# A change to a kernel

A Trainium2 kernel in raw Bass. Each change is traced through the code before it is run; then its result is given, and at the end why.

## The inputs

The reference program's inputs, by name, type and shape:

~~~text
L0_attn_data: float32 [8, 256, 512]
L0_attn_weight: float32 [512, 512]
L0_attn_mask: int32 [512, 512]
L0_ffn_W: float32 [512, 512]
L0_ffn_bias: float32 [512]
L0_ffn_A: float32 [16, 16, 512]
L0_ffn_Bf: float32 [16, 512, 16]
L0_ffn_coeffs: float32 [16]
L0_ffn_scales: float32 [16]
L1_attn_Wq_down: float32 [512, 64]
L1_attn_Wq_up: float32 [64, 512]
L1_attn_Wq_rope: float32 [512, 8192]
L1_attn_Wkv_down: float32 [512, 64]
L1_attn_Wk_up: float32 [64, 512]
L1_attn_Wv_up: float32 [64, 512]
L1_attn_Wk_rope: float32 [512, 64]
L1_attn_Wo: float32 [512, 512]
L1_ffn_w_gate_up: float32 [2752, 512]
L1_ffn_w_down: float32 [512, 1376]
~~~

## The kernel

This version passes the check below. Parts that the changes do not touch are left out, as marked.

~~~python
import concourse.bass as bass
from concourse import mybir
from contextlib import ExitStack
F32 = mybir.dt.float32
F32R = mybir.dt.float32r
I32 = mybir.dt.int32
ALU = mybir.AluOpType
ACT = mybir.ActivationFunctionType
AXX = mybir.AxisListType.X
P = 128
TOK, D = 2048, 512
NT = TOK // P
G = 4
GT = NT // G
GW = GT * P
DC = D // P
S = 256
# ... lines 18 to 20 left out
NI = -(-I_FF // P)
PW = 3 * D // 2
CW = 3 * D
L0_AT = 8 * CW
H = 128
HD, ROPE = 4, 64
# ... lines 27 to 29 left out
EX = 3 * HD
# ... lines 31 to 33 left out
def split_products(nc, out, hi_w, lo_w, hi_x, lo_x, first, last):
    nc.tensor.matmul(out, hi_w, hi_x, start=first, stop=False)
    nc.tensor.matmul(out, lo_w, hi_x, start=False, stop=False)
    return nc.tensor.matmul(out, hi_w, lo_x, start=False, stop=last)
def build(nc, x, wT, mwT, maskT, a_er, b_er, coef, scal, bias, ffw, wdown, wqu, wku, wvu, wrope, wo, out):
    ctx = ExitStack()
    with ctx:
        def sem(name):
            return ctx.enter_context(nc.semaphore(name))
        def sbuf(stack, name, shape, dt):
            return stack.enter_context(nc.sbuf_tensor(name, shape, dt))
        x_mid = nc.dram_tensor("x_mid", (NT, P, D), F32).ap()
        exq = nc.dram_tensor("exq", (H, EX, TOK), F32).ap()
        exk = nc.dram_tensor("exk", (H, EX, TOK), F32).ap()
        att = nc.dram_tensor("att", (H, HD + 1, TOK), F32).ap()
        psum = ctx.enter_context(nc.psum_tensor("psum", [P, 8 * 512], F32))
        def bank(n):
            return psum[:, 512 * n:512 * n + 512]
# ... lines 52 to 60 left out
        WH = sbuf(set_a, "WH", [P, NI * CW], F32R)
        WL = sbuf(set_a, "WL", [P, NI * CW], F32R)
# ... lines 63 to 77 left out
        XTH = sbuf(set_a, "XTH", [P, DC, GW], F32R)
        XTL = sbuf(set_a, "XTL", [P, DC, GW], F32R)
        HH = sbuf(set_a, "HH", [P, 2, GW], F32R)
        HL = sbuf(set_a, "HL", [P, 2, GW], F32R)
        XN = sbuf(set_a, "XN", [P, 2, D], F32)
        RAW = sbuf(set_a, "RAW", [P, 2, CW // 2], F32)
        spread = sbuf(set_a, "spread", [P, DC, P], F32)
        SG = sbuf(set_a, "SG", [P, GW], F32)
        HF = sbuf(set_a, "HF", [P, GW], F32)
        set_a.close()
        set_b = ExitStack()
        XAH = sbuf(set_b, "XAH", [P, DC, TOK], F32R)
        XAL = sbuf(set_b, "XAL", [P, DC, TOK], F32R)
        K1 = sbuf(set_b, "K1", [P, 2, TOK], F32R)
        K2 = sbuf(set_b, "K2", [P, TOK], F32R)
        X1 = sbuf(set_b, "X1", [P, G, 2, GW], F32R)
        X2 = sbuf(set_b, "X2", [P, G, 2, GW], F32R)
        WRH = sbuf(set_b, "WRH", [P, 2, DC * P], F32R)
        WRL = sbuf(set_b, "WRL", [P, 2, DC * P], F32R)
        NM = sbuf(set_b, "NM", [8, 2, P], F32R)
        PB = sbuf(set_b, "PB", [P, 2, 4 * 512], F32)
        WRAW = sbuf(set_b, "WRAW", [P, 2, DC * P], F32)
        VST = sbuf(set_b, "VST", [P, NT, 2, 32], F32)
        VA = sbuf(set_b, "VA", [P, NT, D], F32)
# ... lines 102 to 112 stand in the diff
        b_el = X1[:, 2:4, :, :].rearrange("p a b n -> p (a b) n")
        set_b.close()
        x_loaded, setup_loaded, setup_done = sem("x_loaded"), sem("setup_loaded"), sem("setup_done")
        wts = dict((n, sem(n)) for n in ("w_ready", "b_ready", "cnt_ready", "cnt_sum", "keep_ready", "upd_done",
                                         "weff_done", "mw_done", "wh_done", "bias_bc", "ident0", "ident_done",
                                         "consts_done"))
        def half(W, n):
            return W[:, L0_AT + n * DC * D:L0_AT + (n + 1) * DC * D]
        with nc.Block() as block:
            @block.sync
            def _(sp):
                for dst, src in ((s_coef[:, :], coef), (s_scal[:, :], scal), (s_b[:, :, :], b_er),
                                 (s_a[:, :, :], a_er), (s_wT[:, :], wT), (s_bias[:, :], bias),
                                 (s_mask[:, :], maskT), (s_mw[:, :], mwT)):
                    sp.dma_start(dst, src).then_inc(setup_loaded, 16)
                for g in range(G):
                    sp.dma_start(X[:, GT * g:GT * (g + 1), :],
                                 x[GT * g:GT * (g + 1)].rearrange("t p d -> p t d")).then_inc(x_loaded, 16)
            @block.gpsimd
            def _(pool):
                nc.gpsimd.memset(ident[:, :], 0.0).then_inc(wts["ident0"], 1)
                pool.wait_ge(wts["ident0"], 1)
                nc.gpsimd.affine_select(out=ident[:, :], in_=ident[:, :], compare_op=ALU.not_equal, fill=1.0, base=0,
                                        pattern=[[-1, P]], channel_multiplier=1).then_inc(wts["ident_done"], 1)
            @block.vector
            def _(dve):
# ... lines 139 to 144 left out
                nc.vector.tensor_tensor(s_coef[:, :], s_coef[:, :], s_scal[:, :], ALU.mult).then_inc(wts["w_ready"], 1)
                dve.wait_ge(wts["w_ready"], 1)
                for k in range(2):
                    nc.vector.tensor_scalar(s_b[:, k, :], s_b[:, k, :], s_coef[:, k:k + 1], None,
                                            ALU.mult).then_inc(wts["b_ready"], 1)
# ... lines 150 to 152 left out
                nc.vector.tensor_scalar(bias_half[:, :], bank(5), 0.5, None, ALU.mult).then_inc(setup_done, 1)
# ... lines 154 to 158 left out
                nc.vector.tensor_tensor(m3, m3, s_keep[:, :].unsqueeze(2).broadcast_to([P, DC * D // MB, MB]),
                                        ALU.mult).then_inc(wts["mw_done"], 1)
# ... lines 161 to 165 left out
                nc.vector.tensor_tensor(half(WL, 1), s_mw[:, :], half(WH, 1), ALU.subtract).then_inc(setup_done, 1)
                dve.wait_ge(wts["wh_done"], 2)
                nc.vector.tensor_tensor(half(WL, 0), s_wT[:, :], half(WH, 0), ALU.subtract).then_inc(setup_done, 1)
            @block.scalar
            def _(act):
                act.wait_ge(wts["mw_done"], 1)
                nc.scalar.copy(half(WH, 1), s_mw[:, :]).then_inc(wts["wh_done"], 1)
                act.wait_ge(wts["weff_done"], DC)
                nc.scalar.copy(half(WH, 0), s_wT[:, :]).then_inc(wts["wh_done"], 1)
            @block.tensor
            def _(pe):
                pe.wait_ge(setup_loaded, 8 * 16)
                pe.wait_ge(wts["consts_done"], 2 + P // MB)
                nc.tensor.matmul(bank(5), s_ones[:, :], s_bias[:, :], start=True, stop=True).then_inc(wts["bias_bc"], 1)
                pe.wait_ge(wts["cnt_ready"], 1)
                nc.tensor.matmul(bank(4)[:, 0:DC * D // MB], s_bd[:, :], s_cnt[:, :], start=True,
                                 stop=True).then_inc(wts["cnt_sum"], 1)
                pe.wait_ge(wts["b_ready"], 2)
                for c in range(DC):
                    for k in range(2):
                        last = nc.tensor.matmul(bank(c), s_a[:, k, P * c:P * (c + 1)], s_b[:, k, :], start=(k == 0),
                                                stop=(k == 1))
                    last.then_inc(wts["upd_done"], 1)
# ... lines 189 to 195 left out
        def moments(dve, s, n, srcs):
            for t in range(GT):
                nc.vector.bn_stats(stat[:, t, :], srcs[t]).then_inc(s["stat_step"], 1)
            dve.wait_ge(s["stat_step"], n * (2 * GT) + GT)
            dve.sem_inc(s["waited"], 1)
            for t in range(GT):
                nc.vector.bn_aggr(mv[:, t, :], stat[:, t, :]).then_inc(s["stat_step"], 1)
            dve.wait_ge(s["stat_step"], n * (2 * GT) + 2 * GT)
            nc.vector.tensor_scalar(veps[:, :], mv[:, :, 1], EPS, None, ALU.add).then_inc(s["var"], 1)
        def offsets(dve, s, n):
            dve.wait_ge(s["rstd"], n + 1)
            nc.vector.scalar_tensor_tensor(out=nbias[:, :], in0=mv[:, :, 0], scalar=-1.0, in1=rstd[:, :],
                                           op0=ALU.mult, op1=ALU.mult).then_inc(s["stats"], 1)
        def inverse_root(pool, s, n):
            pool.wait_ge(s["var"], n + 1)
            if n > 0:
                pool.wait_ge(s["normed"], GT * n)
            nc.gpsimd.tensor_tensor(rstd[:, :], veps[:, :], minus_half[:, :], ALU.pow).then_inc(s["rstd"], 1)
        def normalise(act, s, n, group, t, src, dst, wait_slot):
            act.wait_ge(s["stats"], group + 1)
            if wait_slot:
                act.wait_ge(s["transposed"], n - 1)
            nc.scalar.activation(dst, src, ACT.Identity, bias=nbias[:, t:t + 1],
                                 scale=rstd[:, t:t + 1]).then_inc(s["normed"], 1)
        def transpose(pe, s, n, t, src, wait_bank):
            pe.wait_ge(s["normed"], n + 1)
            if wait_bank is not None:
                pe.wait_ge(s["low"], wait_bank)
            for c in range(DC):
                last = nc.tensor.transpose(tp_bank(t)[:, P * c:P * (c + 1)], src[:, P * c:P * (c + 1)], ident[:, :])
            last.then_inc(s["transposed"], 1)
        def chunks(ap):
            return ap.rearrange("p (c n) -> p c n", c=DC)
        def high_half(act, s, n, t, dst):
            act.wait_ge(s["transposed"], n + 1)
            nc.scalar.copy(dst, chunks(tp_bank(t))).then_inc(s["high"], 1)
        def low_half(dve, s, m, t, dst, high):
            dve.wait_ge(s["high"], m + 1)
            nc.vector.tensor_tensor(dst, chunks(tp_bank(t)), high, ALU.subtract).then_inc(s["low"], 1)
# ... lines 235 to 238 left out
        def linear_pe(pe, s, m, w):
            def product(t):
# ... lines 241 to 243 left out
                for c in range(DC):
                    wh, wl = (half(W, w)[:, D * c:D * (c + 1)] for W in (WH, WL))
                    last = split_products(nc, bank(t), XTH[:, c, P * t:P * (t + 1)], XTL[:, c, P * t:P * (t + 1)], wh,
# ... lines 247 to 280 left out
        def gate_up(pe, s, m, g, i):
# ... lines 282 to 286 left out
            for k in range(2):
                for c in range(DC):
                    a = i * CW + k * D + c * P
                    last = split_products(nc, bank(4 + 2 * (i % 2) + k), WH[:, a:a + P], WL[:, a:a + P], XTH[:, c, :],
                                          XTL[:, c, :], c == 0, c == DC - 1)
            last.then_inc(s["gate_up"], 1)
        def down(pe, s, m, g, i, wait_banks):
# ... lines 294 to 297 left out
            for t in range(GT):
                hh, hl = (W[:, i % 2, P * t:P * (t + 1)] for W in (HH, HL))
                last = split_products(nc, bank(t), hh, hl, WH[:, a:a + D], WL[:, a:a + D], i == 0, i == NI - 1)
# ... lines 301 to 335 left out
        def ffn_dve(dve, s, m, g, ln, n, T, T_next, ahead, prior):
            for i in range(NI):
# ... lines 338 to 350 left out
                nc.vector.tensor_tensor(HL[:, i % 2, :], HF[:, :], HH[:, i % 2, :],
                                        ALU.subtract).then_inc(s["hidden_low"], 1)
            order = [("low", 0), ("low", 1), ("res", 0), ("res", 1), ("res", 2), ("low", 2), ("low", 3), ("res", 3)]
            for what, t in order:
                if what == "low" and ahead:
                    low_half(dve, s, m + (t + 4), t, xt(XTL, t), xt(XTH, t))
                elif what == "res":
                    dve.wait_ge(s["products"], m + (t + 1))
# ... lines 359 to 361 left out
        def load_pieces(sp, s, todo, raw_in):
            for n, (src, _, width, _) in enumerate(todo):
                if n >= 2:
                    sp.wait_ge(s["raw_read"], n - 1)
                sp.dma_start(RAW[:, n % 2, 0:width], src).then_inc(raw_in[n % 2], 16)
        def split_piece(pool, s, raw_in, n, piece):
            _, a, width, chunk = piece
            raw = RAW[:, n % 2, 0:width]
            pool.wait_ge(raw_in[n % 2], 16 * (n // 2 + 1))
            nc.gpsimd.tensor_scalar(WH[:, a:a + width], raw, 1.0, 1.0, ALU.mult, ALU.mult).then_inc(s["raw_high"], 1)
            pool.wait_ge(s["raw_high"], n + 1)
            nc.gpsimd.tensor_tensor(WL[:, a:a + width], raw, WH[:, a:a + width], ALU.subtract).then_inc(s["raw_read"], 1)
# ... lines 374 to 379 left out
        LAYERS = (0, 1, 0)
        FF0 = len(LAYERS) * NT
        LG = len(LAYERS) * G
        with nc.Block() as block:
            @block.sync
            def _(sp):
                load_pieces(sp, sa, todo, raw_in)
                for g in range(G):
                    sp.wait_ge(sa["residual"], FF0 + GT * (g + 1))
                    sp.dma_start(x_mid[GT * g:GT * (g + 1)].rearrange("t p d -> p t d"),
                                 X[:, GT * g:GT * (g + 1), :]).then_inc(sa["stored"], 16)
                sp.wait_ge(sa["stored"], 16 * G)
            @block.gpsimd
            def _(pool):
                inverse_root(pool, sa, 0)
                for n in range(LG):
                    inverse_root(pool, sa, n + 1)
                    if n * CW < L0_AT:
                        for k in (2 * n, 2 * n + 1):
                            split_piece(pool, sa, raw_in, k, todo[k])
                pool.wait_ge(sa["products"], FF0)
                for k in range(2 * L0_AT // CW, len(todo)):
                    split_piece(pool, sa, raw_in, k, todo[k])
                for n in range(LG + 1, LG + G):
                    inverse_root(pool, sa, n)
            @block.tensor
            def _(pe):
                for t in range(GT):
                    transpose(pe, sa, t, t, XN[:, t % 2, :], None)
                for layer, w in enumerate(LAYERS):
                    m0 = layer * NT
                    if layer == 0:
                        linear_pe(pe, sa, 0, w)
                    with pe.Fori(int(layer == 0), G) as g:
                        linear_pe(pe, sa, g * GT + m0, w)
                with pe.Fori(0, G - 1) as g:
                    ffn_pe(pe, sa, g * GT + FF0, g, g * GT + (FF0 + GT), True)
                ffn_pe(pe, sa, FF0 + NT - GT, G - 1, 0, False)
            @block.scalar
            def _(act):
                for t in range(GT):
                    normalise(act, sa, t, 0, t, X[:, t, :], XN[:, t % 2, :], t >= 2)
                    high_half(act, sa, t, t, xt(XTH, t))
                for layer, w in enumerate(LAYERS):
                    m0 = layer * NT
                    with act.Fori(0, G) as g:
                        linear_act(act, sa, g * GT + m0, g + G * layer, (g + 1) % G * GT)
                with act.Fori(0, G - 1) as g:
                    ffn_act(act, sa, g * GT + FF0, g, g * GT + (FF0 + GT), g + (LG + 1), g * GT + GT, True)
                ffn_act(act, sa, FF0 + NT - GT, G - 1, 0, 0, 0, False)
            @block.vector
            def _(dve):
# ... lines 432 to 440 left out
                for layer, w in enumerate(LAYERS):
                    m0, last = layer * NT, layer == len(LAYERS) - 1
                    bias_at = None if w else (layer // 2) * NT
                    with dve.Fori(0, G - int(last)) as g:
                        linear_dve(dve, sa, g * GT + m0, g + G * layer, g * GT, (g + 2) % G * GT,
                                   None if bias_at is None else g * GT + bias_at)
                    if last:
                        linear_dve(dve, sa, m0 + NT - GT, G * layer + G - 1, NT - GT, None, bias_at + NT - GT)
                with dve.Fori(0, G - 1) as g:
                    ffn_dve(dve, sa, g * GT + FF0, g, g * GT + (FF0 + GT), g + (LG + 1), g * GT, g * GT + GT, True,
                            g * GT + (FF0 + 2 * GT - NT))
                ffn_dve(dve, sa, FF0 + NT - GT, G - 1, 0, 0, NT - GT, 0, False, 0)
        sb = dense_sems("b_")
        sp1 = dict((n, sem("p_" + n)) for n in ("w_loaded", "wd_high", "wd_low", "c_ps", "k_ps", "c_sb", "k_high",
                                                "k_low", "ex_ps", "ex_high", "ex_low", "v_copied"))
        x_in = [sem(f"x_in{n}") for n in range(2)]
        ex_stored = [sem(f"ex_stored{n}") for n in range(4)]
# ... lines 458 to 597 stand in the diff
        ex_in = [sem(f"m_ex_in{n}") for n in range(G)]
        row_in = [sem(f"m_row_in{n}") for n in range(2)]
        sums_out = [sem(f"m_sums_out{n}") for n in range(G)]
        TURN = 8
        TURNS = UNITS // TURN
        ST = (psum[:, 0:1024], psum[:, 1024:2048])
        MX = (bank(4), bank(5))
        QR = bank(6)
        AUX = bank(7)
        PVO, TR = AUX[:, 0:S], AUX[0:8, S:S + P]
        def active(i, k, lag):
# ... lines 609 to 611 left out
        def wait_unit(eng, s, i, k, lag, per, off):
            if active(i, k, lag):
                eng.wait_ge(s, count(i, k, lag, per, off))
        def wait_dma(eng, sems, i, k, lag, per):
            n = len(sems)
            if active(i, k, lag):
                eng.wait_ge(sems[(k - lag) % n], i * (TURN // n * per) + ((k - lag) // n + 1) * per)
# ... lines 619 to 630 left out
        def sync_step(sp, i, k):
            tg, pair = k % G, i * 2 + k // G
            if active(i, k, 0):
                if tg == 0 and more_pairs(i, k):
                    sp.wait_ge(m["wr_low"], i * 2 + (k // G + 1))
                    sp.dma_start(WRAW[:, (k // G + 1) % 2, :], wrope[bass.ds(i * 2 + (k // G + 1), 1)].rearrange(
                        "a p n -> p (a n)")).then_inc(m["wraw_loaded"], 16)
                wait_unit(sp, m["scores"], i, k, 4, 2, 2)
# ... lines 639 to 645 left out
            if active(i, k, 2):
                wait_unit(sp, m["neg_max"], i, k, 2, 1, 1)
# ... lines 648 to 650 left out
            if active(i, k, 4):
                wait_unit(sp, m["pv_out"], i, k, 4, 1, 1)
                p4, t4 = (i * 2 + (k - 4) // G), (k - 4) % G
                for j in range(4):
                    h, b = j // 2, j % 2
                    c0 = GW * t4 + S * b
                    sp.dma_start(att[bass.ds(p4 * 2 + h, 1), :, c0:c0 + S],
                                 OSB[32 * j:32 * j + HD + 1, k % G, :]).then_inc(sums_out[k % G], 16)
# ... lines 659 to 670 left out
        def split_rope(pool, i, k, w, n):
            pool.wait_ge(m["wraw_loaded"], (n + 1) * 16)
            if not isinstance(i, int) or TURN * i + k > 0:
                pool.wait_ge(m["q_ps"], count(i, k, 0, 1, 0))
            pool.sem_inc(m["waited"], 1)
            nc.gpsimd.tensor_scalar(WRH[:, w, :], WRAW[:, w, :], 1.0, 1.0, ALU.mult,
                                    ALU.mult).then_inc(m["wr_high"], 1)
            pool.wait_ge(m["wr_high"], n + 1)
            nc.gpsimd.tensor_tensor(WRL[:, w, :], WRAW[:, w, :], WRH[:, w, :], ALU.subtract).then_inc(m["wr_low"], 1)
        def pe_step(pe, i, k):
            tg, w = k % G, k // G
            def maxima(j):
# ... lines 683 to 686 left out
                for q in range(2):
                    last = nc.tensor.matmul(MX[j % 2][:, S * q:S * (q + 1)],
                                            X1[0:KM, t1, h, S * b + P * q:S * b + P * (q + 1)],
                                            K1[0:KM, h, GW * t1 + S * b:GW * t1 + S * (b + 1)], start=True, stop=True)
                last.then_inc(m["mx_ps"], 1)
            def queries(cs):
                for c in cs:
                    a = P * c
                    last = split_products(nc, QR, WRH[:, w, a:a + P], WRL[:, w, a:a + P],
# ... lines 696 to 718 left out
            if active(i, k, 3):
# ... lines 720 to 722 left out
                for h in range(2):
                    wait_unit(pe, m["exps"], i, k, 4, 2, h + 1)
                    for b in range(2):
                        for kt in range(2):
# ... lines 727 to 731 left out
                            last = nc.tensor.matmul(o, K2[:, ks], X2[:, t3, h, qs], start=False, stop=True)
                    last.then_inc(m["scores"], 1)
            if active(i, k, 4):
# ... lines 735 to 739 left out
                for kt in range(2):
                    for j in range(4):
                        h, b = j // 2, j % 2
                        last = nc.tensor.matmul(PVO[32 * j:32 * (j + 1), :], VST[:, GT * t4 + 2 * b + kt, h, :],
                                                PB[:, k % 2, 512 * j + S * kt:512 * j + S * (kt + 1)], start=(kt == 0),
                                                stop=(kt == 1))
                last.then_inc(m["pv"], 1)
        def act_step(act, i, k):
# ... lines 748 to 752 left out
            if active(i, k, 0):
# ... lines 754 to 756 left out
                nc.scalar.copy(X2[ROPE:P, tg, 0, :], QR[0:ROPE, :]).then_inc(m["q_high1"], 1)
                nc.scalar.copy(X1[0:ROPE, tg, 1, :], QR[ROPE:P, :])
                nc.scalar.copy(X2[ROPE:P, tg, 1, :], QR[ROPE:P, :]).then_inc(m["q_high"], 1)
# ... lines 760 to 765 left out
        def dve_step(dve, i, k):
# ... lines 767 to 774 left out
            if active(i, k, 0):
                wait_unit(dve, m["q_high1"], i, k, 0, 1, 1)
                nc.vector.tensor_tensor(X2[0:ROPE, tg, 0, :], QR[0:ROPE, :], X1[0:ROPE, tg, 0, :], ALU.subtract)
                wait_unit(dve, m["q_high"], i, k, 0, 1, 1)
                nc.vector.tensor_tensor(X2[0:ROPE, tg, 1, :], QR[ROPE:P, :], X2[ROPE:P, tg, 1, :],
                                        ALU.subtract).then_inc(m["q_low"], 1)
            if active(i, k, 4):
                wait_unit(dve, m["pv"], i, k, 4, 1, 1)
                wait_dma(dve, sums_out, i, k, 8, 64)
                nc.vector.tensor_copy(OSB[:, k % G, :], PVO).then_inc(m["pv_out"], 1)
        with nc.Block() as block:
# ... lines 786 to 812 stand in the diff
        wo_cols = [(0, PW), (PW, 2 * PW), (2 * PW, DC * D)]
        ctodo = [(wo[:, a:b], L0_AT + a, b - a, None) for a, b in wo_cols]
        NWO = len(ctodo)
        ctodo += [p for i in range(NI) for p in pieces(i)]
        NUM = (XN[:, 0, :], XN[:, 1, :], SG[:, :])
        DEN = (bias_half[:, :], HF[:, :])
        o = dict((n, sem("o_" + n)) for n in ("zeros", "spread", "recip", "factor", "quotient"))
        num_in = [sem(f"o_num_in{n}") for n in range(3)]
        den_in = [sem(f"o_den_in{n}") for n in range(2)]
        def ot(W, Z, g):
            return Z[:, :, :] if g % 2 == 0 else half(W, 1).rearrange("p (c n) -> p c n", c=DC)
        with nc.Block() as block:
            @block.sync
            def _(sp):
                load_pieces(sp, sc, ctodo, craw_in)
                for g in range(G):
                    sp.wait_ge(sc["residual"], NT + GT * (g + 1))
                    sp.dma_start(out[GT * g:GT * (g + 1)].rearrange("t p d -> p t d"),
                                 X[:, GT * g:GT * (g + 1), :]).then_inc(sc["stored"], 16)
                sp.wait_ge(sc["stored"], 16 * G)
            @block.gpsimd
            def _(pool):
                nc.gpsimd.memset(spread[:, :, :], 0.0).then_inc(o["zeros"], 1)
                pool.wait_ge(o["zeros"], 1)
                for c in range(DC):
                    v = spread[:, c, :].rearrange("p (h d) -> p h d", d=HD)
                    nc.gpsimd.affine_select(out=v, in_=v, compare_op=ALU.not_equal, fill=1.0, base=-c * P // HD,
                                            pattern=[[-1, P // HD], [0, HD]],
                                            channel_multiplier=1).then_inc(o["spread"], 1)
                for k, piece in enumerate(ctodo):
                    if k == NWO + 12:
                        inverse_root(pool, sc, 0)
                    if k == NWO + 2 * L0_AT // CW:
                        pool.wait_ge(sc["products"], NT)
                    split_piece(pool, sc, craw_in, k, piece)
                for n in range(1, G):
                    inverse_root(pool, sc, n)
            @block.tensor
            def _(pe):
                def factors(g):
                    pe.wait_ge(o["recip"], g + 1)
                    for c in range(DC):
                        n = DC * g + c
                        if n >= GT:
                            pe.wait_ge(o["quotient"], n - GT + 1)
                        nc.tensor.matmul(bank(4 + c), spread[:, c, :], DEN[g % 2], start=True,
                                         stop=True).then_inc(o["factor"], 1)
                pe.wait_ge(o["spread"], DC)
                factors(0)
                pe.wait_ge(sc["raw_read"], NWO)
# ... lines 863 to 873 stand in the diff
                                                  c == DC - 1)
                        last.then_inc(sc["products"], 1)
                for t in range(GT):
                    transpose(pe, sc, t, t, XN[:, t % 2, :], None)
                with pe.Fori(0, G - 1) as g:
                    ffn_pe(pe, sc, g * GT + NT, g, g * GT + GT, True)
                ffn_pe(pe, sc, 2 * NT - GT, G - 1, 0, False)
            @block.scalar
            def _(act):
                def load_den(g):
                    if g >= 2:
                        act.wait_ge(o["factor"], DC * (g - 1))
                    act.dma_start(DEN[g % 2], att[:, HD, GW * g:GW * (g + 1)]).then_inc(den_in[g % 2], 16)
                def load_num(n):
                    g, c = n // DC, n % DC
                    if n >= 3:
                        act.wait_ge(sc["low"], n - 2)
                    act.dma_start(NUM[n % 3], att[32 * c:32 * (c + 1), 0:HD, GW * g:GW * (g + 1)]
                                  ).then_inc(num_in[n % 3], 16)
# ... lines 893 to 896 left out
                for g in range(G):
                    act.dma_start(X[:, GT * g:GT * (g + 1), :], x_mid[GT * g:GT * (g + 1)].rearrange("t p d -> p t d")
                                  ).then_inc(sc["loaded"], 16)
                for n in range(G * DC):
# ... lines 901 to 903 left out
                    act.wait_ge(o["quotient"], n + 1)
                    if g >= 2:
                        act.wait_ge(sc["products"], GT * (g - 1))
                    nc.scalar.copy(ot(WH, XTH, g)[:, c, :], NUM[n % 3]).then_inc(sc["high"], 1)
                    if 1 <= n and n + 2 < G * DC:
                        load_num(n + 2)
                for t in range(GT):
                    normalise(act, sc, t, 0, t, X[:, t, :], XN[:, t % 2, :], t >= 2)
                    high_half(act, sc, t, t, xt(XTH, t))
                with act.Fori(0, G - 1) as g:
                    ffn_act(act, sc, g * GT + NT, g, g * GT + GT, g + 1, g * GT + GT, True)
                ffn_act(act, sc, 2 * NT - GT, G - 1, 0, 0, 0, False)
            @block.vector
            def _(dve):
                def invert(g):
                    dve.wait_ge(den_in[g % 2], 16 * (g // 2 + 1))
                    nc.vector.reciprocal(DEN[g % 2], DEN[g % 2]).then_inc(o["recip"], 1)
# ... lines 921 to 937 stand in the diff
                        add_projection(g - 1, c)
                add_projection(G - 1, 0)
                add_projection(G - 1, 1)
                dve.wait_ge(sc["residual"], GT)
                moments(dve, sc, 0, [X[:, t, :] for t in range(GT)])
                offsets(dve, sc, 0)
                add_projection(G - 1, 2)
                add_projection(G - 1, 3)
                for t in range(GT):
                    low_half(dve, sc, NT + t, t, xt(XTL, t), xt(XTH, t))
                with dve.Fori(0, G - 1) as g:
                    ffn_dve(dve, sc, g * GT + NT, g, g * GT + GT, g + 1, g * GT, g * GT + GT, True, g * GT + 2 * GT)
                ffn_dve(dve, sc, 2 * NT - GT, G - 1, 0, 0, NT - GT, 0, False, 0)
_ORDER = ("x", "wT", "mwT", "maskT", "a_er", "b_er", "coef", "scal", "bias", "ffw", "wdown", "wqu", "wku", "wvu",
          "wrope", "wo")
def kernel(**inputs):
# ... lines 954 to 958 left out
    def rows(w):
# ... lines 960 to 998 left out
~~~

## The check

Each version is built for the chip and then run in the instruction-level simulator with its race detector on. The run must end, and the outputs must be finite and agree with the reference within bounds. A version can fail by a data race, a semaphore race, a deadlock, NaN or inf, wrong values, a read of memory that it has not written, or a refusal by the build. The simulator fills memory that was never written with NaN and refuses most reads of bytes that still belong to an earlier tile.

## Change 1, to the kernel above

~~~diff
--- before.py
+++ after.py
@@ -102,11 +102,11 @@
         OSB = sbuf(set_b, "OSB", [P, G, S], F32)
         WUP = sbuf(set_b, "WUP", [P, 2, D], F32)
         MXS = sbuf(set_b, "MXS", [P, 2, 8], F32)
+        b_xn = sbuf(set_b, "b_xn", [P, 2, D], F32)
+        b_wdh = sbuf(set_b, "b_wdh", [P, DC, 2 * P], F32R)
+        b_wdl = sbuf(set_b, "b_wdl", [P, DC, 2 * P], F32R)
         b_x = PB[:, :, :].rearrange("p a (t d) -> p a t d", t=GT)
-        b_xn = WRAW
         b_wd = VST[:, :, :, :].rearrange("p a b c -> p (a b c)")
-        b_wdh = WRH[:, :, :].rearrange("p a (b n) -> p (a b) n", n=2 * P)
-        b_wdl = WRL[:, :, :].rearrange("p a (b n) -> p (a b) n", n=2 * P)
         b_c = OSB[:, 0:2, :].rearrange("p a b -> p (a b)")
         b_kt = X2[:, 0, 0, :]
         b_eh = X1[:, 0:2, :, :].rearrange("p a b n -> p (a b) n")
@@ -458,140 +458,136 @@
         NEX = 2 * DC
         NOUT = NEX + GT
         NSLOT = 4
+        def all_stored(eng):
+            for n in range(NSLOT):
+                eng.wait_ge(ex_stored[n], 16 * 3 * NEX * G // NSLOT)
         def ex_bank(n):
             return bank((2 + n) % 4)
-        with nc.Block() as block:
-            @block.gpsimd
-            def _(pool):
-                for g in range(G):
-                    inverse_root(pool, sb, g)
-            @block.sync
-            def _(sp):
-                def load_x(g):
-                    if g >= 2:
-                        sp.wait_ge(sb["normed"], GT * (g - 1))
-                    sp.dma_start(b_x[:, g % 2, :, :], x_mid[GT * g:GT * (g + 1)].rearrange("t p d -> p t d")
-                                 ).then_inc(x_in[g % 2], 16)
-                load_x(0)
-                for dst, src in ((b_wd, wdown), (WUP[0:ROPE, 0, :], wqu), (WUP[ROPE:P, 0, :], wku),
-                                 (WUP[ROPE:P, 1, :], wvu)):
-                    sp.dma_start(dst, src).then_inc(sp1["w_loaded"], 16)
-                load_x(1)
-                for g in range(G):
-                    if g + 2 < G:
-                        load_x(g + 2)
-                    for n in range(NEX):
-                        c, eh, el = n % DC, b_eh[:, n % NSLOT, :], b_el[:, n % NSLOT, :]
-                        ex, rows = (exq, ((0, eh), (1, eh), (2, el))) if n < DC else (exk, ((0, eh), (2, eh), (1, el)))
-                        for r, src in rows:
-                            sp.wait_ge(sp1["ex_high" if src is eh else "ex_low"], NEX * g + n + 1)
-                            sp.dma_start(ex[32 * c:32 * (c + 1), HD * r:HD * (r + 1), GW * g:GW * (g + 1)],
-                                         src.bitcast(F32)).then_inc(ex_stored[n % NSLOT], 16)
-                for n in range(NSLOT):
-                    sp.wait_ge(ex_stored[n], 16 * 3 * NEX * G // NSLOT)
-            @block.vector
-            def _(dve):
-                def x_moments(g):
-                    dve.wait_ge(x_in[g % 2], 16 * (g // 2 + 1))
-                    moments(dve, sb, g, [b_x[:, g % 2, t, :] for t in range(GT)])
-                def x_low(n):
-                    low_half(dve, sb, n, n % GT, XAL[:, :, P * n:P * (n + 1)], XAH[:, :, P * n:P * (n + 1)])
-                x_moments(0)
-                offsets(dve, sb, 0)
-                dve.wait_ge(sp1["wd_high"], 1)
-                nc.vector.tensor_tensor(b_wdl, b_wd.rearrange("p (c n) -> p c n", c=DC), b_wdh,
-                                        ALU.subtract).then_inc(sp1["wd_low"], 1)
-                x_moments(1)
-                for n in range(GT):
-                    x_low(n)
-                for g in range(G):
-                    dve.wait_ge(sp1["k_high"], g + 1)
-                    nc.vector.tensor_tensor(K2[ROPE:P, GW * g:GW * (g + 1)], bank(1)[ROPE:P, :], b_kt[ROPE:P, :],
-                                            ALU.subtract).then_inc(sp1["k_low"], 1)
+        def project_pool(pool):
+            for g in range(G):
+                inverse_root(pool, sb, g)
+        def project_sync(sp):
+            def load_x(g):
+                if g >= 2:
+                    sp.wait_ge(sb["normed"], GT * (g - 1))
+                sp.dma_start(b_x[:, g % 2, :, :], x_mid[GT * g:GT * (g + 1)].rearrange("t p d -> p t d")
+                             ).then_inc(x_in[g % 2], 16)
+            load_x(0)
+            for dst, src in ((b_wd, wdown), (WUP[0:ROPE, 0, :], wqu), (WUP[ROPE:P, 0, :], wku),
+                             (WUP[ROPE:P, 1, :], wvu)):
+                sp.dma_start(dst, src).then_inc(sp1["w_loaded"], 16)
+            load_x(1)
+            for g in range(G):
+                if g + 2 < G:
+                    load_x(g + 2)
+                for n in range(NEX):
+                    c, eh, el = n % DC, b_eh[:, n % NSLOT, :], b_el[:, n % NSLOT, :]
+                    ex, rows = (exq, ((0, eh), (1, eh), (2, el))) if n < DC else (exk, ((0, eh), (2, eh), (1, el)))
+                    for r, src in rows:
+                        sp.wait_ge(sp1["ex_high" if src is eh else "ex_low"], NEX * g + n + 1)
+                        sp.dma_start(ex[32 * c:32 * (c + 1), HD * r:HD * (r + 1), GW * g:GW * (g + 1)],
+                                     src.bitcast(F32)).then_inc(ex_stored[n % NSLOT], 16)
+            all_stored(sp)
+        def project_dve(dve):
+            def x_moments(g):
+                dve.wait_ge(x_in[g % 2], 16 * (g // 2 + 1))
+                moments(dve, sb, g, [b_x[:, g % 2, t, :] for t in range(GT)])
+            def x_low(n):
+                low_half(dve, sb, n, n % GT, XAL[:, :, P * n:P * (n + 1)], XAH[:, :, P * n:P * (n + 1)])
+            x_moments(0)
+            offsets(dve, sb, 0)
+            dve.wait_ge(sp1["wd_high"], 1)
+            nc.vector.tensor_tensor(b_wdl[:, :, :], b_wd.rearrange("p (c n) -> p c n", c=DC), b_wdh[:, :, :],
+                                    ALU.subtract).then_inc(sp1["wd_low"], 1)
+            x_moments(1)
+            for n in range(GT):
+                x_low(n)
+            for g in range(G):
+                dve.wait_ge(sp1["k_high"], g + 1)
+                nc.vector.tensor_tensor(K2[ROPE:P, GW * g:GW * (g + 1)], bank(1)[ROPE:P, :], b_kt[ROPE:P, :],
+                                        ALU.subtract).then_inc(sp1["k_low"], 1)
+                if g + 1 < G:
+                    dve.wait_ge(sb["normed"], GT * (g + 1))
+                    offsets(dve, sb, g + 1)
+                for n in range(NEX):
+                    k = NEX * g + n
+                    dve.wait_ge(sp1["ex_high"], k + 1)
+                    if k >= NSLOT:
+                        dve.wait_ge(ex_stored[n % NSLOT], 48 * (k // NSLOT))
+                    nc.vector.tensor_tensor(b_el[:, n % NSLOT, :], ex_bank(n), b_eh[:, n % NSLOT, :],
+                                            ALU.subtract).then_inc(sp1["ex_low"], 1)
+                    if n % 2 and g + 1 < G:
+                        x_low(GT * (g + 1) + n // 2)
+                if g + 2 < G:
+                    x_moments(g + 2)
+        def project_act(act):
+            def x_normalise(n):
+                normalise(act, sb, n, n // GT, n % GT, b_x[:, n // GT % 2, n % GT, :], b_xn[:, n % 2, :], n >= 2)
+            def x_high(n):
+                high_half(act, sb, n, n % GT, XAH[:, :, P * n:P * (n + 1)])
+            act.wait_ge(sp1["w_loaded"], 16 * 4)
+            nc.scalar.copy(b_wdh[:, :, :], b_wd.rearrange("p (c n) -> p c n", c=DC)).then_inc(sp1["wd_high"], 1)
+            for n in range(GT):
+                x_normalise(n)
+                x_high(n)
+            for g in range(G):
+                at = slice(GW * g, GW * (g + 1))
+                act.wait_ge(sp1["c_ps"], g + 1)
+                nc.scalar.copy(b_c, bank(0)).then_inc(sp1["c_sb"], 1)
+                act.wait_ge(sp1["k_ps"], g + 1)
+                if g > 0:
+                    act.wait_ge(sp1["k_low"], g)
+                nc.scalar.copy(b_kt[ROPE:P, :], bank(1)[ROPE:P, :])
+                nc.scalar.copy(K2[0:ROPE, at], bank(1)[0:ROPE, :])
+                nc.scalar.copy(K1[0:ROPE, 0, at], bank(1)[0:ROPE, :])
+                nc.scalar.copy(K1[0:ROPE, 1, at], bank(1)[0:ROPE, :]).then_inc(sp1["k_high"], 1)
+                for n in range(NEX):
+                    k = NEX * g + n
+                    act.wait_ge(sp1["ex_ps"], NOUT * g + n + 1)
+                    if k >= NSLOT:
+                        act.wait_ge(ex_stored[n % NSLOT], 48 * (k // NSLOT))
+                    nc.scalar.copy(b_eh[:, n % NSLOT, :], ex_bank(n)).then_inc(sp1["ex_high"], 1)
                     if g + 1 < G:
-                        dve.wait_ge(sb["normed"], GT * (g + 1))
-                        offsets(dve, sb, g + 1)
-                    for n in range(NEX):
-                        k = NEX * g + n
-                        dve.wait_ge(sp1["ex_high"], k + 1)
-                        if k >= NSLOT:
-                            dve.wait_ge(ex_stored[n % NSLOT], 48 * (k // NSLOT))
-                        nc.vector.tensor_tensor(b_el[:, n % NSLOT, :], ex_bank(n), b_eh[:, n % NSLOT, :],
-                                                ALU.subtract).then_inc(sp1["ex_low"], 1)
-                        if n % 2 and g + 1 < G:
-                            x_low(GT * (g + 1) + n // 2)
-                    if g + 2 < G:
-                        x_moments(g + 2)
-            @block.scalar
-            def _(act):
-                def x_normalise(n):
-                    normalise(act, sb, n, n // GT, n % GT, b_x[:, n // GT % 2, n % GT, :], b_xn[:, n % 2, :], n >= 2)
-                def x_high(n):
-                    high_half(act, sb, n, n % GT, XAH[:, :, P * n:P * (n + 1)])
-                act.wait_ge(sp1["w_loaded"], 16 * 4)
-                nc.scalar.copy(b_wdh, b_wd.rearrange("p (c n) -> p c n", c=DC)).then_inc(sp1["wd_high"], 1)
-                for n in range(GT):
-                    x_normalise(n)
-                    x_high(n)
-                for g in range(G):
-                    at = slice(GW * g, GW * (g + 1))
-                    act.wait_ge(sp1["c_ps"], g + 1)
-                    nc.scalar.copy(b_c, bank(0)).then_inc(sp1["c_sb"], 1)
-                    act.wait_ge(sp1["k_ps"], g + 1)
-                    if g > 0:
-                        act.wait_ge(sp1["k_low"], g)
-                    nc.scalar.copy(b_kt[ROPE:P, :], bank(1)[ROPE:P, :])
-                    nc.scalar.copy(K2[0:ROPE, at], bank(1)[0:ROPE, :])
-                    nc.scalar.copy(K1[0:ROPE, 0, at], bank(1)[0:ROPE, :])
-                    nc.scalar.copy(K1[0:ROPE, 1, at], bank(1)[0:ROPE, :]).then_inc(sp1["k_high"], 1)
-                    for n in range(NEX):
-                        k = NEX * g + n
-                        act.wait_ge(sp1["ex_ps"], NOUT * g + n + 1)
-                        if k >= NSLOT:
-                            act.wait_ge(ex_stored[n % NSLOT], 48 * (k // NSLOT))
-                        nc.scalar.copy(b_eh[:, n % NSLOT, :], ex_bank(n)).then_inc(sp1["ex_high"], 1)
-                        if g + 1 < G:
-                            if n % 2:
-                                x_high(GT * (g + 1) + n // 2)
-                            else:
-                                x_normalise(GT * (g + 1) + n // 2)
-                    for t in range(GT):
-                        act.wait_ge(sp1["ex_ps"], NOUT * g + NEX + t + 1)
-                        nc.scalar.copy(VA[:, GT * g + t, :], ex_bank(NEX + t)).then_inc(sp1["v_copied"], 1)
-            @block.tensor
-            def _(pe):
-                def x_transpose(n):
-                    transpose(pe, sb, n, n % GT, b_xn[:, n % 2, :], n - 3 if n >= GT else None)
-                for n in range(GT):
-                    x_transpose(n)
-                for g in range(G):
-                    at = slice(GW * g, GW * (g + 1))
-                    pe.wait_ge(sb["low"], GT * (g + 1))
-                    pe.wait_ge(sp1["wd_low"], 1)
-                    if g > 0:
-                        pe.wait_ge(sp1["v_copied"], GT * g)
-                    for k, signal in ((0, "c_ps"), (1, "k_ps")):
-                        for c in range(DC):
-                            last = split_products(nc, bank(k), b_wdh[:, c, P * k:P * (k + 1)],
-                                                  b_wdl[:, c, P * k:P * (k + 1)], XAH[:, c, at], XAL[:, c, at],
-                                                  c == 0, c == DC - 1)
-                        last.then_inc(sp1[signal], 1)
-                    pe.wait_ge(sp1["c_sb"], g + 1)
-                    for n in range(NOUT):
-                        if n == 2:
-                            pe.wait_ge(sp1["k_low"], g + 1)
-                        if n >= NSLOT:
-                            pe.wait_ge(sp1["ex_low"], NEX * g + n - NSLOT + 1)
-                        c = n % DC
-                        if n < DC:
-                            w, r = WUP[0:ROPE, 0, P * c:P * (c + 1)], b_c[0:ROPE, :]
-                        elif n < NEX:
-                            w, r = WUP[ROPE:P, 0, P * c:P * (c + 1)], b_c[ROPE:P, :]
+                        if n % 2:
+                            x_high(GT * (g + 1) + n // 2)
                         else:
-                            w, r = b_c[ROPE:P, P * (n - NEX):P * (n - NEX + 1)], WUP[ROPE:P, 1, :]
-                        nc.tensor.matmul(ex_bank(n), w, r, start=True, stop=True).then_inc(sp1["ex_ps"], 1)
-                        if n % 2 and n < NEX and g + 1 < G:
-                            x_transpose(GT * (g + 1) + n // 2)
+                            x_normalise(GT * (g + 1) + n // 2)
+                for t in range(GT):
+                    act.wait_ge(sp1["ex_ps"], NOUT * g + NEX + t + 1)
+                    nc.scalar.copy(VA[:, GT * g + t, :], ex_bank(NEX + t)).then_inc(sp1["v_copied"], 1)
+        def project_pe(pe):
+            def x_transpose(n):
+                transpose(pe, sb, n, n % GT, b_xn[:, n % 2, :], n - 3 if n >= GT else None)
+            for n in range(GT):
+                x_transpose(n)
+            for g in range(G):
+                at = slice(GW * g, GW * (g + 1))
+                pe.wait_ge(sb["low"], GT * (g + 1))
+                pe.wait_ge(sp1["wd_low"], 1)
+                if g > 0:
+                    pe.wait_ge(sp1["v_copied"], GT * g)
+                for k, signal in ((0, "c_ps"), (1, "k_ps")):
+                    for c in range(DC):
+                        last = split_products(nc, bank(k), b_wdh[:, c, P * k:P * (k + 1)],
+                                              b_wdl[:, c, P * k:P * (k + 1)], XAH[:, c, at], XAL[:, c, at],
+                                              c == 0, c == DC - 1)
+                    last.then_inc(sp1[signal], 1)
+                pe.wait_ge(sp1["c_sb"], g + 1)
+                for n in range(NOUT):
+                    if n == 2:
+                        pe.wait_ge(sp1["k_low"], g + 1)
+                    if n >= NSLOT:
+                        pe.wait_ge(sp1["ex_low"], NEX * g + n - NSLOT + 1)
+                    c = n % DC
+                    if n < DC:
+                        w, r = WUP[0:ROPE, 0, P * c:P * (c + 1)], b_c[0:ROPE, :]
+                    elif n < NEX:
+                        w, r = WUP[ROPE:P, 0, P * c:P * (c + 1)], b_c[ROPE:P, :]
+                    else:
+                        w, r = b_c[ROPE:P, P * (n - NEX):P * (n - NEX + 1)], WUP[ROPE:P, 1, :]
+                    nc.tensor.matmul(ex_bank(n), w, r, start=True, stop=True).then_inc(sp1["ex_ps"], 1)
+                    if n % 2 and n < NEX and g + 1 < G:
+                        x_transpose(GT * (g + 1) + n // 2)
         m = dict((n, sem("m_" + n)) for n in (
             "ones", "vst_init", "wraw_loaded", "wr_high", "wr_low", "q_ps", "q_high1", "q_high", "q_low", "mx_ps", "maxed", "max_t",
             "neg_max", "waited", "scores", "exps", "vst", "pv", "pv_out"))
@@ -786,27 +782,38 @@
             @block.sync
             def _(sp):
                 sp.dma_start(WRAW[:, 0, :], wrope[0]).then_inc(m["wraw_loaded"], 16)
+                project_sync(sp)
                 sp.wait_ge(m["ones"], 1)
                 steps(sp, sync_step)
                 for n in range(G):
                     sp.wait_ge(sums_out[n], 64 * UNITS // G)
             @block.gpsimd
             def _(pool):
+                split_rope(pool, 0, 0, 0, 0)
+                pool.wait_ge(sp1["wd_low"], 1)
                 nc.gpsimd.memset(VST[:, :, :, :], 0.0).then_inc(m["vst_init"], 1)
                 pool.wait_ge(m["vst_init"], 1)
                 nc.gpsimd.memset(VST[:, :, :, HD:HD + 1], 1.0).then_inc(m["vst_init"], 1)
+                project_pool(pool)
                 pool.wait_ge(m["vst_init"], 2)
-                split_rope(pool, 0, 0, 0, 0)
+                pool.wait_ge(sp1["v_copied"], NT)
                 steps(pool, pool_step)
             @block.vector
             def _(dve):
                 nc.vector.memset(K1[ROPE:96, :, :].bitcast(F32), 1.0).then_inc(m["ones"], 1)
+                project_dve(dve)
                 steps(dve, dve_step)
             @block.scalar
             def _(act):
+                project_act(act)
+                all_stored(act)
                 steps(act, act_step)
             @block.tensor
             def _(pe):
+                project_pe(pe)
+                pe.wait_ge(sp1["v_copied"], NT)
+                pe.wait_ge(sp1["ex_low"], NEX * G)
+                pe.wait_ge(sb["low"], NT)
                 steps(pe, pe_step)
         sc = dense_sems("c_")
         craw_in = [sem(f"c_raw_in{n}") for n in range(2)]
@@ -863,11 +870,12 @@
                 for g in range(G):
                     if g + 1 < G:
                         factors(g + 1)
-                    pe.wait_ge(sc["low"], DC * (g + 1))
                     for t in range(GT):
                         if g > 0:
                             pe.wait_ge(sc["residual"], GT * (g - 1) + t + 1)
                         for c in range(DC):
+                            if t == 0:
+                                pe.wait_ge(sc["low"], DC * g + c + 1)
                             wh, wl = (half(W, 0)[:, D * c:D * (c + 1)] for W in (WH, WL))
                             last = split_products(nc, bank(t), ot(WH, XTH, g)[:, c, P * t:P * (t + 1)],
                                                   ot(WL, XTL, g)[:, c, P * t:P * (t + 1)], wh, wl, c == 0,
@@ -921,17 +929,27 @@
                 def add_projection(g, t):
                     dve.wait_ge(sc["products"], GT * g + t + 1)
                     residual(sc, t, GT * g, 1.0, sc["residual"])
+                def divide(n):
+                    dve.wait_ge(o["factor"], n + 1)
+                    dve.wait_ge(num_in[n % 3], 16 * (n // 3 + 1))
+                    nc.vector.tensor_tensor(NUM[n % 3], NUM[n % 3], bank(4 + n % DC),
+                                            ALU.mult).then_inc(o["quotient"], 1)
+                def quotient_low(n):
+                    g, c = n // DC, n % DC
+                    dve.wait_ge(sc["high"], n + 1)
+                    if g >= 2:
+                        dve.wait_ge(sc["products"], GT * (g - 1))
+                    nc.vector.tensor_tensor(ot(WL, XTL, g)[:, c, :], NUM[n % 3], ot(WH, XTH, g)[:, c, :],
+                                            ALU.subtract).then_inc(sc["low"], 1)
                 invert(0)
+                divide(0)
                 for n in range(G * DC):
                     g, c = n // DC, n % DC
-                    if c == 0 and g + 1 < G:
+                    if n + 1 < G * DC:
+                        divide(n + 1)
+                    quotient_low(n)
+                    if c == 1 and g + 1 < G:
                         invert(g + 1)
-                    dve.wait_ge(o["factor"], n + 1)
-                    dve.wait_ge(num_in[n % 3], 16 * (n // 3 + 1))
-                    nc.vector.tensor_tensor(NUM[n % 3], NUM[n % 3], bank(4 + c), ALU.mult).then_inc(o["quotient"], 1)
-                    dve.wait_ge(sc["high"], n + 1)
-                    nc.vector.tensor_tensor(ot(WL, XTL, g)[:, c, :], NUM[n % 3], ot(WH, XTH, g)[:, c, :],
-                                            ALU.subtract).then_inc(sc["low"], 1)
                     if n == DC:
                         dve.wait_ge(sc["loaded"], 16 * G)
                     if g > 0:
~~~

### Trace

1. Hunks in order.
   - Allocation: `b_xn` [P,2,512], `b_wdh` and `b_wdl` [P,4,256] become own tensors; they no longer alias `WRAW`, `WRH`, `WRL`. `b_x` on `PB`, `b_wd` on `VST`, `b_c` on `OSB`, `b_kt` on `X2` and `b_eh`/`b_el` on `X1` remain aliases.
   - Projection: its own `nc.Block()` is removed; the bodies become `project_pool`, `project_sync`, `project_dve`, `project_act`, `project_pe`. `all_stored(eng)` is new and covers the four `ex_stored` semaphores.
   - Attention block: each engine calls its `project_*` before `steps`. Pool gains waits on `sp1["wd_low"]` and `sp1["v_copied"]`, and `split_rope` moves to the front. ACT gains `all_stored`; PE gains three waits.
   - Last block, PE: one wait on `sc["low"]` for 4(g+1) becomes one per `c` at `t == 0`.
   - Last block, DVE: `divide` and `quotient_low` are separate, `divide(n + 1)` runs before `quotient_low(n)`, and `invert(g + 1)` moves to `c == 1`.

2. Space. The three new tensors are 4096 B each per partition, 12288 B. XAH, XAL and VA are 98304; K1, X1, X2 and PB are 65536; K2 is 8192; WRH, WRL, WRAW, VST, OSB and WUP are 24576; NM is 1024 and MXS 64. That is 197696 before and 209984 after. The Trainium skill's SBUF page gives about 208 KiB usable, so about 2,800 B remain for what lives outside `set_b`. X cannot be among it: 197696 + 32768 would already exceed the limit in the earlier version. Identity is 512 B and the statistics tiles are small. The remaining allocations are left out, so the total cannot be formed; nothing printed shows an overflow.

3. New aliases. Does the early WRAW load damage projection data? `WRAW` is written by `sp.dma_start(WRAW[:, 0, :], wrope[0])`, while the normalised rows now go to the separate `b_xn`. `split_rope(pool, 0, 0, 0, 0)` writes `WRH`/`WRL` slot 0 after `wraw_loaded` reaches 16, while projection uses `b_wdh`/`b_wdl`. The separate names close it. With i=0 and k=0 the `q_ps` wait inside `split_rope` is skipped, so Pool passes this call with only the WRAW DMA behind it.

4. VST against `b_wd`. Pool's memset of `VST` overwrites `b_wd`. Its readers are ACT's copy (`wd_high`) and DVE's subtraction (`wd_low`), and the latter first waits `wd_high` 1. So `pool.wait_ge(sp1["wd_low"], 1)` orders the memset after both reads, and no race arises. What that wait holds up is a different question.

5. Pool's queue is now: `split_rope`; wait `wd_low` ≥ 1; memset VST; wait `vst_init` 1; memset ones; `project_pool`. The last runs `inverse_root(pool, sb, 0)`, which waits `sb["var"]` ≥ 1 and then does `...ALU.pow).then_inc(s["rstd"], 1)`. Thus the first increment of `sb["rstd"]` stands behind the `wd_low` wait.

6. Who raises `wd_low`? One instruction, in `project_dve`: the `b_wdl` subtraction. DVE's queue before it is:
   - `memset` of K1, raising `ones`;
   - `x_moments(0)`: wait `x_in[0]` ≥ 16, four `bn_stats`, wait `stat_step` 4, four `bn_aggr`, wait 8, then `veps`, raising `var` to 1;
   - `offsets(dve, sb, 0)`, whose first line is `dve.wait_ge(s["rstd"], n + 1)`, with n=0 a wait for 1;
   - wait `wd_high` ≥ 1, then the subtraction raising `wd_low`.

   So DVE stops at `rstd` ≥ 1 before it reaches the subtraction.

7. Can `rstd` reach 1 some other way? `sb = dense_sems("b_")` is a set of its own, apart from `sa` and `sc`. The printed increment of `s["rstd"]` is in `inverse_root`, and for `sb` it is called only from `project_pool`. The other printed engines do not supply it: SP loads x and weights; ACT copies `b_wdh`, raises `wd_high` to 1, then stops in `normalise` at `stats` ≥ 1, which DVE's `offsets` would raise; PE stops in `transpose` at `normed` ≥ 1. The removed code had `inverse_root` as Pool's only work in the separate block, with no `wd_low` wait before it.

8. Values at the stop: `var` = 1, `rstd` = 0, `wd_high` = 1, `wd_low` = 0, `stats` = 0, `normed` = 0. Pool waits for `wd_low` 1; DVE waits for `rstd` 1. Each increment sits behind the other's wait on an in-order queue. No timing of DMAs or of the other engines opens this cycle, so it is met on every schedule.

9. The other merged edges, briefly. SP leaves `project_sync` only after `all_stored`: each slot expects 16·3·8·4/4 = 384, and eight uses of three DMAs at 16 each give 384. The DRAM rows would have landed before `sync_step` reads them. ACT waits the same before it overwrites X1, which carries `b_eh`/`b_el`. PE waits `v_copied` 16, `ex_low` 32 and `low` 16 before reusing banks; these equal the increments (16 VA copies, 32 subtractions, 16 low halves). K1's memset covers partitions 64–95 while projection writes 0–63. These would hold if reached; the lines of several step functions are left out.

10. Last block, `NUM`. ACT loads slot n%3 for n≥3 after `low` ≥ n−2, meaning `quotient_low(n-3)` is complete, the last reader of that slot. For n=3 the wait is `low` ≥ 1. `divide(n + 1)` touches slot (n+1)%3, and `quotient_low(n)` slot n%3, so they do not meet.

11. Last block, ordering. `divide(4)` runs at n=3 and needs `factor` 5, hence `recip` 2; `invert(1)` runs at n=1, earlier. `factors(1)` finishes with n=7, needing `quotient` 4, given by `divide(3)` at n=2. A middle trip: `factors(2)` ends at n=11, needing `quotient` 8, from `divide(7)` at n=6; the `add_projection` calls for group 0 before it use products PE issued before `factors(2)`. PE's new wait at g=3, c=3 is `low` 16, the total of `quotient_low` increments. No cycle is found there.

12. Weighing. The Pool/DVE cycle of steps 5 to 8 lies at the opening of the merged block and is certain from printed lines. The narrow space total is only a possibility that hidden allocations would decide. The forecast is a deadlock: Pool at `wd_low`, DVE at `rstd`, with the remaining engines held behind them.

Verdict before the run: it deadlocks (chance of passing: 3 in 100).

### Result

The version deadlocked.

~~~text
DeadlockException: Deadlock detected!
simulate(): machine quiescent with 50 timeline(s) still parked — deadlock:
  core 0 I-3028: parked on SemWait { wait: SyncWait { sync_type: semaphore, id: 147, ant_name: Some("b_normed"), wait_mode: sem_ge_imm, wait_value: Some(4), wait_reg: None }, receive_overhead_ns: 0 }
  core 0 I-3739: parked on SemWait { wait: SyncWait { sync_type: semaphore, id: 170, ant_name: Some("p_wd_low"), wait_mode: sem_ge_imm, wait_value: Some(1), wait_reg: None }, receive_overhead_ns: 35 }
  core 0 I-3928: parked on SemWait { wait: SyncWait { sync_type: semaphore, id: 145, ant_name: Some("b_rstd"), wait_mode: sem_ge_imm, wait_value: Some(1), wait_reg: None }, receive_overhead_ns: 7 }
[cut]
~~~

## Trying a fix

Steps 5 to 8 found this cycle. In the printed part of the cut message, I-3739 waits for `p_wd_low` 1, I-3928 for `b_rstd` 1 and I-3028 for `b_normed` 4. A repair must issue `inverse_root` before Pool's `wd_low` wait.

~~~diff
--- before.py
+++ after.py
@@ -791,9 +791,9 @@
             def _(pool):
                 split_rope(pool, 0, 0, 0, 0)
+                project_pool(pool)
                 pool.wait_ge(sp1["wd_low"], 1)
                 nc.gpsimd.memset(VST[:, :, :, :], 0.0).then_inc(m["vst_init"], 1)
                 pool.wait_ge(m["vst_init"], 1)
                 nc.gpsimd.memset(VST[:, :, :, HD:HD + 1], 1.0).then_inc(m["vst_init"], 1)
-                project_pool(pool)
                 pool.wait_ge(m["vst_init"], 2)
                 pool.wait_ge(sp1["v_copied"], NT)
~~~

`inverse_root(pool, sb, 0)` needs only `var` 1, so DVE gets `rstd` 1 and goes on to raise `wd_low`. The later three calls wait for `var` and `normed`, and nothing in the projection needs the VST memsets. These still follow `wd_low`, so `b_wd` stays protected, and they precede `steps`. Space and counts do not change. The remaining risk is a race in left-out step lines or the last block, which the deadlock hid. Chance of passing: 88 in 100.

The patched version passed the check.

The run confirms that the cycle is gone and that no second fault hid behind it in the simulator; the patched version was not run on a chip. The patch cures the fault; both `VST` memsets now follow all four `inverse_root` calls. "A repair must issue `inverse_root`" first is false: DVE's `b_wdl` subtraction could move ahead of `offsets(dve, sb, 0)`, since `wd_high` needs only `w_loaded`.

## Why change 1 failed

The rule that decides the case comes from the code: each engine's queue is in order, and two increments that each sit behind a wait that only the other increment can meet can never be made. Before the merge, Pool ran `inverse_root` alone in the earlier block, with no `wd_low` wait ahead of it. A chip would hang too, since the Trainium skill's page on debugging hangs lists unsatisfiable semaphore waits as a cause; not run.

The trace in hindsight. Steps 5 to 8 decided it and hold. The recounts agree: 209984 bytes for the printed tensors, about 2,800 left, 384 per `ex_stored` semaphore, `low` 16 and `ex_low` 32. The patched version keeps the same allocations and last block, so the tight space of step 2 and the reordering of steps 10 and 11 pass the check together with the rest; no run tested either alone. Steps 2 and 9 rested partly on left-out lines, as they said.

To carry over. When an engine gains a wait ahead of older work, as in a merge of separate blocks, check whether the instruction that raises that semaphore stands behind a wait that depends, directly or through other engines, on something the delayed work produces.
